# A change to a kernel

A Trainium2 kernel in raw Bass. Each change is traced through the code before it is run; then its result is given, and at the end why.

## The inputs

The reference program's inputs, by name, type and shape:

~~~text
x: float32 [12500, 128]
src: int32 [200000]
dst: int32 [200000]
edge_attr_4: float32 [200000, 4]
edge_attr_64: float32 [200000, 64]
edge_weight: float32 [200000]
node_vec1: float32 [12500, 1]
L0_gnn_W_self: float32 [128, 128]
L0_gnn_b_self: float32 [128]
L0_gnn_W_neigh: float32 [128, 128]
L0_gnn_b_neigh: float32 [128]
L0_gnn_scale: float32 [256]
L0_gnn_offset: float32 [256]
L1_gnn_W_sc0: float32 [32, 32]
L1_gnn_W_sc1: float32 [32, 32]
L1_gnn_W_l1_0: float32 [32, 32]
L1_gnn_W_l1_1: float32 [32, 32]
L1_gnn_W_fc1: float32 [64, 64]
L1_gnn_W_fc2: float32 [64, 128]
L1_gnn_W_l2_A0: float32 [32, 32]
L1_gnn_W_l2_B0: float32 [32, 32]
L1_gnn_W_l2_C1: float32 [32, 32]
L1_gnn_W_l2_D1: float32 [32, 32]
L1_gnn_W_l3_A: float32 [32, 1]
L1_gnn_W_l3_B: float32 [32, 1]
~~~

## The kernel

This version passes the check below. Parts that the changes do not touch are left out, as marked.

~~~python
import concourse.bass as bass
from concourse import mybir
from contextlib import ExitStack
F32 = mybir.dt.float32
I32 = mybir.dt.int32
ALU = mybir.AluOpType
ACT = mybir.ActivationFunctionType
AX = mybir.AxisListType
P = 128
N = 12500
E = 200000
D = 128
MUL = 32
EF = 64
TH = 4
HE = P * TH
TS = 2 * TH
SG = 2 * HE
NSG = -(-E // SG)
NFULL = E // SG
LAST = E - SG
TWICE = NFULL * SG - LAST
NH = 2 * NSG
IDLE = TWICE // HE * TH
W = 40
NT = max(N + W + 4, -(-N // 512) * 512)
FAR = 1.0e6
NP = P
CB = 4
BN = NP * CB
NB = -(-N // BN)
NPADB = NB * BN
PLAST = (N - (NB - 1) * BN) // CB
# ... lines 34 to 46 stand in the diff
HLAST = (N - (NHB - 1) * HB) // HC
def sweep(eng, body, first, last, lo, hi, ring=UN):
    for s in range(first, lo):
        body(s, s // ring, s % ring)
    with eng.Fori(lo // ring, hi // ring) as q:
        for j in range(ring):
            body(q * ring + j, q, j)
    for s in range(hi, last):
        body(s, s // ring, s % ring)
def at(s, q, j, back, ring=UN):
    return s - back, q + (j - back) // ring, (j - back) % ring
def settle(eng, mark):
    eng.sem_inc(mark, 1)
def done(eng, signal, step, back=0):
    if not isinstance(step, int) or step >= back:
        eng.wait_ge(signal, step - back + 1)
def uses(eng, signal, rnd, each):
    if not isinstance(rnd, int) or rnd > 0:
        eng.wait_ge(signal, rnd * each)
def refine(dve, v, r0, t, r, steps, m):
    dve.scalar_tensor_tensor(out=t[:, 0, :], in0=r0, scalar=-0.5, in1=v, op0=ALU.mult, op1=ALU.mult).then_inc(steps, 1)
    dve.wait_ge(steps, m * 3 + 1)
    dve.tensor_tensor(t[:, 1, :], t[:, 0, :], r0, ALU.mult).then_inc(steps, 1)
    dve.wait_ge(steps, m * 3 + 2)
    dve.scalar_tensor_tensor(out=r, in0=t[:, 1, :], scalar=1.5, in1=r0, op0=ALU.add, op1=ALU.mult).then_inc(steps, 1)
    dve.wait_ge(steps, m * 3 + 3)
def graph_layers(nc, a, out):
    with ExitStack() as ctx:
        def sb(name, shape, dt=F32):
            return ctx.enter_context(nc.sbuf_tensor(name, shape, dt))
        def sem(name):
            return ctx.enter_context(nc.semaphore(name))
        def bank(name, shape, scope):
            return scope.enter_context(nc.psum_tensor(name, shape, F32))
        base_d = nc.dram_tensor("base_scratch", (N, D), F32, kind="Internal").ap()
        f_d = nc.dram_tensor("f_scratch", (NPADB, D), F32, kind="Internal").ap()
        xs_d = nc.dram_tensor("xs_scratch", (NPADB, 2 * D), F32, kind="Internal").ap()
        passed, cleared, z_st = sem("passed"), sem("cleared"), [sem(f"sums_zeroed{i}") for i in range(NTAB)]
        sums_d = [nc.dram_tensor(f"sums_scratch{i}", (NPAD, D), F32, kind="Internal").ap() for i in range(NTAB)]
        ang_d = nc.dram_tensor("angle_scratch", (1, NPADB), F32, kind="Internal").ap()
        hid_d = nc.dram_tensor("hid_scratch", (NSG * P, TS // 2 * P), F32, kind="Internal").ap()
        dstf = sb("dstf", [P, NH, TH])
# ... lines 89 to 96 stand in the diff
        ident = sb("ident", [P, P])
        ones = sb("ones", [P, P])
        self_wT = sb("self_wT", [P, D])
        neigh_wT = sb("neigh_wT", [P, D])
        node_w = sb("node_w", [P, 2 * D])
        fc1_w = sb("fc1_w", [P, 2 * EF])
        fc2_w = sb("fc2_w", [P, 2 * D])
        lin_w = sb("lin_w", [P, 5, D])
        bias4 = sb("bias4", [1, 2, CB, D])
        vecs = sb("vecs", [P, 4, D])
        attr = sb("attr", [NP, NB * CB])
        attr_s = sb("attr_s", [NP, NB * CB])
        attr_h = sb("attr_h", [NP, NHB * HC])
        ZPART = NPAD * D // P // ZSPLIT
        assert ZPART * ZSPLIT * P == NPAD * D
# ... lines 112 to 121 left out
        srow_p = early.enter_context(nc.sbuf_tensor("srow_first", [P, NPRE, SG], I32))
# ... lines 123 to 125 left out
        with ExitStack() as s0:
            def tmp(name, shape, dt=F32):
                return s0.enter_context(nc.sbuf_tensor(name, shape, dt))
# ... lines 129 to 133 left out
            part_f = tmp("part_f", [P, 1])
            w_nat = tmp("w_nat", [P, 2, D])
            rows = tmp("rows", [1, 4, D])
# ... lines 137 to 163 left out
            with nc.Block() as block:
                @block.sync
                def _(sp):
# ... lines 167 to 171 left out
                    for g in range(NPRE):
# ... lines 173 to 175 left out
                        sp.dma_start(srow_p[:, g, :],
                                     a["src"][of_g].rearrange("(o e) -> o e", o=1).to_broadcast([P, SG])).then_inc(first_ld[g], 16)
# ... lines 178 to 183 left out
                    sp.dma_start(rows[:, 0:2, :], a["L0_gnn_scale"].rearrange("(o b d) -> o b d", o=1, b=2)).then_inc(wts_in, 16)
                    sp.dma_start(rows[:, 2:4, :], a["L0_gnn_offset"].rearrange("(o b d) -> o b d", o=1, b=2)).then_inc(wts_in, 16)
# ... lines 186 to 191 left out
                    sp.dma_start(attr_r[0:NB - 1, :, :].rearrange("b p c -> b (p c)"),
                                 a["node_vec1"][0:(NB - 1) * BN].rearrange("(b n) o -> b (n o)", b=NB - 1)).then_inc(wts_in, 16)
                    sp.dma_start(attr_r[NB - 1:NB, 0:PLAST, :].rearrange("b p c -> b (p c)"),
                                 a["node_vec1"][(NB - 1) * BN:N].rearrange("(b n) o -> b (n o)", b=1)).then_inc(wts_in, 16)
                    sp.dma_start(attr_rh[0:NHB - 1, :, :].rearrange("b p c -> b (p c)"),
                                 a["node_vec1"][0:(NHB - 1) * HB].rearrange("(b n) o -> b (n o)", b=NHB - 1)).then_inc(wts_in, 16)
                    sp.dma_start(attr_rh[NHB - 1:NHB, 0:HLAST, :].rearrange("b p c -> b (p c)"),
                                 a["node_vec1"][(NHB - 1) * HB:N].rearrange("(b n) o -> b (n o)", b=1)).then_inc(wts_in, 16)
                @block.scalar
                def _(act):
# ... lines 202 to 204 left out
                    for i in range(NTAB):
                        for z in range(ZSPLIT):
                            act.dma_start(sums_d[i].rearrange("(p r) d -> p (r d)", p=P)[:, z * ZPART:(z + 1) * ZPART],
                                          zeros[:, :]).then_inc(z_st[i], 16)
                @block.gpsimd
                def _(pool):
# ... lines 211 to 217 left out
                    pool.memset(ident[:, :], 0.0).then_inc(idn, 1)
# ... lines 219 to 222 left out
                    pool.affine_select(out=ident[:, :], in_=ident[:, :], compare_op=ALU.not_equal, fill=1.0,
                                       base=0, pattern=[[-1, P]], channel_multiplier=1).then_inc(idf, 1)
                @block.vector
                def _(dve):
                    step = 0
                    def link(ins):
                        nonlocal step
                        step += 1
                        ins.then_inc(step0, 1)
                        dve.wait_ge(step0, step)
# ... lines 233 to 238 stand in the diff
                    dve.tensor_copy(dst_r[:, 3, :], dst_i[:, 3, :]).then_inc(rows_f, 1)
                    dve.wait_ge(rows_f, 2)
                    dve.tensor_reduce(ext[:, 0, :], dst_r[:, :, :], AX.X, ALU.min)
                    dve.tensor_reduce(ext[:, 1, 0:3], dst_r[:, 0:3, :], AX.X, ALU.max)
                    link(dve.scalar_tensor_tensor(out=own[:, :], in0=dst_r[:, 3, :], scalar=FAR, in1=dst_r[:, 3, :],
                                                  op0=ALU.is_lt, op1=ALU.mult))
                    link(dve.tensor_reduce(ext[:, 1, 3:4], own[:, :], AX.X, ALU.max))
                    link(dve.tensor_tensor(span[:, :], ext[:, 1, :], ext[:, 0, :], ALU.subtract))
                    dve.wait_ge(idf, 1)
                    dve.tensor_tensor(diag[:, :, :], ident[0:98, None, 0:98].to_broadcast([98, 4, 98]),
                                      ext[:, 0, :, None].to_broadcast([98, 4, 98]), ALU.mult).then_inc(diag_d, 1)
                    dve.tensor_reduce(span1[:, :], span[:, :], AX.X, ALU.max).then_inc(span_d, 1)
# ... lines 251 to 258 stand in the diff
                    link(dve.tensor_scalar(tot[:, 2:3], tot[:, 1:2], ROUND, ROUND, ALU.add, ALU.subtract))
                    dve.tensor_copy(npass_i[:, :], tot[:, 2:3])
                    dve.wait_ge(rows_t, 1)
                    for k in range(TH):
# ... lines 263 to 266 left out
                    link(dve.tensor_scalar(base0[:, :], ps_b[:, :], float(N), None, ALU.min))
                    dve.tensor_copy(base[:, :], base0[:, :])
                    dve.tensor_copy(base_i[:, :], base0[0:1, :])
                    dve.tensor_scalar(more[:, 0:1], tot[:, 2:3], 1.5, None, ALU.is_gt)
                    link(dve.tensor_scalar(floor[:, :], iota_f[0:1, 0:NHB - 1], float(HB), None, ALU.mult))
                    dve.tensor_tensor(under[:, 4:NH - 4].rearrange("o (h c) -> o h c", c=2 * UN),
                                      base0[0:1, 4:NH - 4].rearrange("o (h c) -> o h c", c=2 * UN),
                                      floor[:, :, None].to_broadcast([1, NHB - 1, 2 * UN]), ALU.is_lt)
                    link(dve.tensor_scalar(under[:, NH - 4:NH], base0[0:1, NH - 4:NH], float((NHB - 1) * HB), None, ALU.is_lt))
# ... lines 276 to 293 left out
                def _(pe):
# ... lines 295 to 304 left out
                    pe.transpose(ps_s[:, :], span1[:, :], ident[0:98, 0:98]).then_inc(span_t, 1)
# ... lines 306 to 312 left out
                    pe.matmul(ps_v[:, :, :], ones[0:1, :], rows[:, :, :], start=True, stop=True).then_inc(wT_d, 1)
        def rows_of(t, b):
            n = used(b) * CB if t.shape[0] < NPADB else BN
            return t[bass.ds(b * BN, n), :].rearrange("(p c) d -> p (c d)", c=CB)
        def used(b):
            return PLAST if isinstance(b, int) and b == NB - 1 else NP
        def flat(tile):
            return tile.rearrange("p c d -> p (c d)")
        def live(b):
            return not isinstance(b, int) or 0 <= b < NB
# ... lines 323 to 328 left out
        def live_sg(s):
            return not isinstance(s, int) or 0 <= s < NSG
        def live_self(b):
            return not isinstance(b, int) or 0 <= b < NHB
        assert NHB * UN == NSG
        with ExitStack() as s2:
            def tmp(name, shape, dt=F32):
                return s2.enter_context(nc.sbuf_tensor(name, shape, dt))
            def sem(name):
                return s2.enter_context(nc.semaphore(name))
            src_s = tmp("src_s", [P, UN, TS], I32)
            srow_s = tmp("srow_s", [P, UN, SG], I32)
            ew_s = tmp("ew_s", [P, UN, TS])
            xw_s = tmp("xw_s", [W, UN, 2, D])
# ... lines 343 to 351 stand in the diff
            vals = tmp("vals", [P, UN, TS, D])
            past = tmp("past", [P, NH, TH])
            e64_s = tmp("e64_s", [P, UN, TS, EF])
            eT = tmp("eT", [P, 2, TS // 2, P])
# ... lines 356 to 371 left out
            ps_n = [bank(f"ps_n{i}", [W, TH, P], s2) for i in range(2)]
            ps_v = [bank(f"ps_v{i}", [P, TH, D], s2) for i in range(2)]
            ps_t = bank("ps_et", [P, TS // 2, P], s2)
            ps_h = [bank(f"ps_eh{i}", [P, TS // 2, P], s2) for i in range(2)]
# ... lines 376 to 382 stand in the diff
            hid_st = [sem(f"n_hid_st{i}") for i in range(UN)]
            e_tr, e_eT, e_fc1, e_sig, e_hid = sem("e_tr"), sem("e_eT"), sem("e_fc1"), sem("e_sig"), sem("e_hid")
            x_ld, res_st = sem("self_x_ld"), sem("self_res_st")
            w_in, w_scaled = sem("late_w_in"), sem("late_w_scaled")
            s_keep = sem("self_keep")
            s_tr, s_xT, s_mm, s_relu = sem("self_tr"), sem("self_xT"), sem("self_mm"), sem("self_relu")
# ... lines 389 to 402 stand in the diff
                    @block.sync
                    def _(sp):
                        def loads(s, q, j):
                            b0 = sp.value_load(near_i[0:1, bass.ds(s * 2, 1)], min_val=0, max_val=N - W)
                            b1 = sp.value_load(near_i[0:1, bass.ds(s * 2 + 1, 1)], min_val=0, max_val=N - W)
                            e0 = first_edge(sp, s)
                            done(sp, n_to, s, UN)
                            settle(sp, passed)
                            done(sp, n_psv, s, UN)
                            settle(sp, passed)
                            if not is_first(s):
                                sp.dma_start(src_s[:, j, :].rearrange("p (h k) -> p h k", h=2),
                                             edges_of(a["src"], e0, False)).then_inc(ld[j], 16)
                                sp.dma_start(srow_s[:, j, :],
                                             a["src"][bass.ds(e0, SG)].rearrange("(o e) -> o e", o=1).to_broadcast([P, SG])).then_inc(ld[j], 16)
                                sp.dma_start(ew_s[:, j, :].rearrange("p (h k) -> p h k", h=2),
                                             edges_of(a["edge_weight"], e0, False)).then_inc(ld[j], 16)
                            sp.dma_start(xw_s[:, j, 0, :], a["x"][bass.ds(b0, W), :]).then_inc(xw_ld[j], 16)
                            sp.dma_start(xw_s[:, j, 1, :], a["x"][bass.ds(b1, W), :]).then_inc(xw_ld[j], 16)
                            done(sp, e_tr, s, UN)
                            if not is_first(s):
                                sp.dma_start(e64_s[:, j, :, :].rearrange("p (h k) e -> p h (k e)", h=2),
                                             edges_of(a["edge_attr_64"], e0, True)).then_inc(e64_ld[j], 16)
# ... lines 426 to 429 left out
                        def late_weights():
                            n = 0
                            def put(to, fro):
                                nonlocal n
                                sp.dma_start(to, fro).then_inc(w_in, 16)
# ... lines 435 to 450 left out
                        def body(s, q, j):
                            if isinstance(s, int) and s == NSG - UN:
                                late_weights()
                            if live_sg(s):
                                loads(s, q, j)
                                if j == 2:
                                    done(sp, s_xT, q, 1)
                                    done(sp, s_keep, q, 1)
                                    sp.dma_start(x_in[0:self_used(q), :, :].rearrange("p c d -> p (c d)"),
                                                 self_rows(a["x"], self_used(q), q)).then_inc(x_ld, 16)
                            if j == 3 and live_self(q - 2):
                                done(sp, s_res, q - 2)
                                sp.dma_start(self_rows(base_d, self_used(q - 2), q - 2),
                                             res[0:self_used(q - 2), :, :].rearrange("p c d -> p (c d)")).then_inc(res_st, 16)
                            m, r, i = at(s, q, j, 3)
                            if live_sg(m):
                                done(sp, e_hid, m)
                                sp.dma_start(hid_d[bass.ds(m * P, P), :],
                                             hid[:, i, :, :].rearrange("p t e -> p (t e)")).then_inc(hid_st[i], 16)
                        sweep(sp, body, 0, NSG + 2 * UN, 8, 192)
                        for i in range(UN):
                            sp.wait_ge(hid_st[i], 16 * len(range(i, NSG, UN)))
                        sp.wait_ge(res_st, 16 * NHB)
                    @block.vector
                    def _(dve):
                        def self_statistics(b):
# ... lines 477 to 479 left out
                            last.then_inc(s_stat, 1)
                            dve.wait_ge(s_stat, b * 2 + 1)
# ... lines 482 to 484 left out
                            last.then_inc(s_stat, 1)
                            dve.wait_ge(s_stat, b * 2 + 2)
                            dve.tensor_scalar(var[:, :], mv[:, :, 1], 1e-9, None, ALU.add).then_inc(s_var, 1)
                        def self_result(b):
                            done(dve, s_sd, b)
                            dve.reciprocal(r0[:, :], sd[:, :]).then_inc(s_rs, 1)
# ... lines 491 to 495 left out
                            last.then_inc(s_cen, 1)
                            done(dve, s_cen, b)
                            dve.tensor_tensor(hn[:, :, :], hn[:, :, :], vecs[0:NP, 0, None, :].to_broadcast([NP, HC, D]),
                                              ALU.mult).then_inc(s_hn, 1)
                            done(dve, s_hn, b)
                            done(dve, s_keep, b)
                            dve.tensor_tensor(hn[:, :, :], hn[:, :, :], x_keep[:, :, :], ALU.add).then_inc(s_add, 1)
                            done(dve, s_add, b)
                            uses(dve, res_st, b, 16)
                            dve.tensor_tensor(res[:, :, :], hn[:, :, :], offs[:, None, :].to_broadcast([NP, HC, D]),
                                              ALU.add).then_inc(s_res, 1)
                        def late_weights():
                            dve.wait_ge(w_in, 16 * 24)
# ... lines 509 to 514 left out
                            dve.tensor_scalar(fc2_w[:, :], fc2_w[:, :], 1.0 / 8.0, None, ALU.mult).then_inc(w_scaled, 1)
                            dve.wait_ge(w_scaled, 1)
# ... lines 517 to 523 left out
                        def body(s, q, j):
# ... lines 525 to 532 left out
                        def edge_part(s, q, j):
                            k = j % 2
                            first = is_first(s)
                            rows = (srow_p if first else srow_s)[:, j, :].rearrange("p (h e k) -> p h k e", h=2, k=TH)
# ... lines 537 to 539 left out
                            else:
                                uses(dve, ld[j], loads_so_far(q, j), 48)
                            done(dve, n_to, s, 1)
                            dve.tensor_copy(srcf[:, :], (src_p if first else src_s)[:, j, :]).then_inc(n_srcf, 1)
                            done(dve, n_hot, s, 1)
                            dve.tensor_tensor(rel[:, :, :], dst0[:, bass.ds(s * 2, 2), :],
                                              near0[:, bass.ds(s * 2, 2), None].to_broadcast([P, 2, TH]),
# ... lines 547 to 555 stand in the diff
                                last = dve.tensor_scalar(hot[:, k, t, :], iota_f[:, 0:W],
# ... lines 557 to 575 stand in the diff
                            done(dve, e_sig, s)
                            uses(dve, hid_st[j], q, 16)
                            dve.scalar_tensor_tensor(out=hid[:, j, :, :], in0=sig[:, k, :, :], scalar=1.679,
                                                     in1=ps_h[k][:, :, :], op0=ALU.mult, op1=ALU.mult).then_inc(e_hid, 1)
                        sweep(dve, body, 0, NSG + 3, 4, 192)
                        dve.tensor_scalar(base[:, :], base[:, :], float(W), None, ALU.add).then_inc(n_bases, 1)
                        dve.wait_ge(n_bases, 1)
                        dve.tensor_tensor(past[:, :, :], dst0[:, :, :], base[:, :, None].to_broadcast([P, NH, TH]),
                                          ALU.is_lt).then_inc(n_bases, 1)
                        dve.tensor_scalar(near0[:, :], base[:, :], float(N - W), None, ALU.min).then_inc(n_bases, 1)
                        dve.wait_ge(n_bases, 3)
                        dve.scalar_tensor_tensor(out=dst0[:, :, :], in0=past[:, :, :], scalar=FAR, in1=dst0[:, :, :],
                                                 op0=ALU.mult, op1=ALU.add).then_inc(n_bases, 1)
# ... lines 589 to 591 left out
                    def _(pe):
                        def body(s, q, j):
                            m, r, i = at(s, q, j, 1)
                            if live_sg(m):
# ... lines 596 to 599 left out
                                for t in range(TS):
                                    last = pe.matmul(ps_v[t // TH][:, t % TH, :], near[:, k, t, :], xw_s[:, i, t // TH, :],
                                                     start=True, stop=True)
                                last.then_inc(n_psv, 1)
                            if live_sg(s):
# ... lines 605 to 608 left out
                                else:
                                    uses(pe, e64_ld[j], loads_so_far(q, j), 16)
                                done(pe, e_eT, s, 1)
                                for t in range(TS // 2):
                                    last = pe.transpose(ps_t[:, t, :], e64[:, j, 2 * t:2 * t + 2, :].rearrange("p t e -> p (t e)"),
                                                        ident[:, :])
                                last.then_inc(e_tr, 1)
# ... lines 616 to 624 stand in the diff
                                pe.matmul(ps_h[k][:, :, :], fc1_w[:, :], eT[:, k, :, :], start=True, stop=True).then_inc(e_fc1, 1)
                            if j == 3 and live_self(q):
                                uses(pe, x_ld, q + 1, 16)
                                done(pe, s_xT, q, 1)
                                for c in range(HC):
                                    last = pe.transpose(ps_self[:, 0, c, 0:NP], x_in[:, c, :], ident[0:NP, 0:NP])
                                last.then_inc(s_tr, 1)
                            if j == 0 and live_self(q - 1):
                                done(pe, s_xT, q - 1)
                                done(pe, s_relu, q - 1, 1)
                                pe.matmul(ps_self[0:NP, 1, :, :], ones[0:1, 0:NP], bias4[:, 0, 0:HC, :], start=True, stop=False,
                                          skip_group_check=True)
                                for c in range(HC):
                                    last = pe.matmul(ps_self[0:NP, 1, c, :], xT[:, c, :], self_wT[:, :], start=False,
                                                     stop=(c == HC - 1), skip_group_check=True)
                                last.then_inc(s_mm, 1)
                        sweep(pe, body, 0, NSG + 1, 4, 192)
                    @block.scalar
                    def _(act):
                        def body(s, q, j):
                            m, r, i = at(s, q, j, 1)
                            if live_sg(m):
# ... lines 647 to 650 left out
                                act.copy(vals[:, i, TH:TS, :], ps_v[1][:, :, :]).then_inc(n_vals, 1)
                            if live_sg(s):
# ... lines 653 to 655 left out
                                act.copy(eT[:, k, :, :], ps_t[:, :, :]).then_inc(e_eT, 1)
# ... lines 657 to 659 left out
                                act.copy(near[:, k, TH:TS, :], ps_n[1][:, :, :]).then_inc(n_near, 1)
                                done(act, e_fc1, s)
                                done(act, e_hid, s, 2)
                                act.activation(sig[:, k, :, :], ps_h[k][:, :, :], ACT.Sigmoid).then_inc(e_sig, 1)
                            if j == 3 and live_self(q):
                                uses(act, x_ld, q + 1, 16)
                                done(act, s_add, q, 1)
                                act.copy(x_keep[:, :, :], x_in[:, :, :]).then_inc(s_keep, 1)
                                done(act, s_tr, q)
                                done(act, s_mm, q, 1)
                                act.copy(xT[:, :, :], ps_self[:, 0, :, 0:NP]).then_inc(s_xT, 1)
                            if j == 0 and live_self(q - 1):
                                done(act, s_mm, q - 1)
                                done(act, s_cen, q - 1, 1)
                                act.activation(h[:, :, :], ps_self[0:NP, 1, :, :], ACT.Relu).then_inc(s_relu, 1)
                            if j == 1 and live_self(q - 1):
                                done(act, s_var, q - 1)
                                done(act, s_rs, q - 1, 1)
                                act.activation(sd[:, :], var[:, :], ACT.Sqrt).then_inc(s_sd, 1)
# ... lines 679 to 706 stand in the diff
                nc.all_engine_barrier(sems_to_clear=range(nums[0], nums[0] + len(nums)))
        early.close()
        g_stage, g_tr, g_lin, g_th, g_arg, g_trig = (sem("g_stage"), sem("g_tr"), sem("g_lin"), sem("g_th"), sem("g_arg"),
                                                     sem("g_trig"))
        g_xs, g_sin, g_t, g_y, g_st, g_var = sem("g_xs"), sem("g_sin"), sem("g_t"), sem("g_y"), sem("g_st"), sem("g_var")
# ... lines 712 to 721 left out
                                                  e_seg, e_sums, e_lin, e_add1, e_add, e_bases,
                                                  g_stage, g_tr, g_lin, g_th, g_arg, g_trig, g_xs, g_sin, g_t, g_y,
                                                  g_st, g_var, g_sd, g_rs, g_nw, g_nb, g_o, g_out]
        table = sb("table", [P, 2, NT])
        with ExitStack() as s3:
# ... lines 727 to 733 stand in the diff
            y = tmp("y_m", [NP, 2, CB, D])
            pack = tmp("pack", [NP, UN, CB, 2, D])
            f_sb = tmp("f_sb", [NP, UN, CB, D])
            x1T = tmp("x1T", [P, 2, CB, NP])
            st6 = tmp("st6_m", [NP, 2, CB, 6])
# ... lines 739 to 743 left out
            rs = tmp("rs_m", [NP, 2, CB])
            ps_m = [bank(f"ps_mm{i}", [NP, CB, D], s3) for i in range(2)]
            ps_n = bank("ps_mn", [P, CB, P], s3)
            ps_t = bank("ps_mt", [P, CB, P], s3)
            ps_f = [bank(f"ps_mf{i}", [NP, CB, 2 * D], s3) for i in range(2)]
# ... lines 749 to 755 stand in the diff
            m_var = [sem("m_var_h"), sem("m_var_y")]
            m_sd = [sem("m_sd_h"), sem("m_sd_y")]
            m_nw = [sem("m_nw_h"), sem("m_nw_y")]
            m_rs = [sem("m_rs_h"), sem("m_rs_y")]
            m_cen, m_hs, m_y, m_x1 = sem("m_cen"), sem("m_hs"), sem("m_y"), sem("m_x1")
            m_tr, m_x1T, m_f, m_pk = sem("m_tr"), sem("m_x1T"), sem("m_f"), sem("m_pk")
            def quad(r, i):
                return r * (TR // UN) + i // UN, i % UN
            with nc.Block() as block:
                @block.sync
                def _(sp):
# ... lines 767 to 794 stand in the diff
                            done(pool, m_x1, m, 2)
                            pool.tensor_tensor(y[:, i % 2, :, :], h[:, i % 2, :, :],
                                               vecs[0:NP, 1, None, :].to_broadcast([NP, CB, D]), ALU.mult).then_inc(m_hs, 1)
# ... lines 798 to 813 stand in the diff
                            k = i % 2
                            done(pe, m_nT, b)
                            done(pe, m_relu, b, 2)
                            pe.matmul(ps_m[k][:, :, :], ones[0:1, 0:NP], bias4[:, 1, :, :], start=True, stop=False,
                                      skip_group_check=True)
                            for c in range(CB):
                                last = pe.matmul(ps_m[k][:, c, :], nT[:, k, c, :], neigh_wT[:, :],
                                                 start=False, stop=(c == CB - 1), skip_group_check=True)
                            last.then_inc(m_mm, 1)
                        m, r, i = at(s, q, j, 5, TR)
                        if live(m):
                            done(pe, m_x1, m)
                            done(pe, m_x1T, m, 1)
                            for c in range(CB):
                                last = pe.transpose(ps_t[:, c, 0:NP], pack[:, i % UN, c, 0, :], ident[0:NP, 0:NP])
# ... lines 829 to 838 left out
                def _(act):
# ... lines 840 to 846 left out
                    def body(b, q, j):
                        if live(b):
                            act.copy(clear[:, bass.ds(b * (2 * NT // NB), 2 * NT // NB)], blank[:, :]).then_inc(cleared, 1)
                            done(act, m_sum, b)
                            done(act, m_mm, b, 2)
                            act.copy(nT[:, j % 2, :, :], ps_n[:, :, 0:NP]).then_inc(m_nT, 1)
# ... lines 853 to 865 left out
                        if live(m):
                            done(act, m_pk, m)
                            act.dma_start(rows_of(xs_d, m), pack[:, i, :, :, :].rearrange("p c g d -> p (c g d)")).then_inc(pk_st[i], 16)
                            act.dma_start(rows_of(f_d, m), flat(f_sb[:, i, :, :])).then_inc(pk_st[i], 16)
# ... lines 870 to 880 left out
                    for i in range(UN):
                        act.wait_ge(pk_st[i], 32 * len(range(i, NB, UN)))
                @block.vector
                def _(dve):
                    def statistics(m, rows, which, eps):
# ... lines 886 to 895 left out
                        dve.tensor_scalar(var[:, which, :], mv[:, which, :, 1], eps, None, ALU.add).then_inc(m_var[which], 1)
# ... lines 897 to 905 left out
                    def body(b, q, j):
# ... lines 907 to 921 left out
        with ExitStack() as s4:
            def tmp(name, shape, dt=F32):
                return s4.enter_context(nc.sbuf_tensor(name, shape, dt))
# ... lines 925 to 930 left out
            hot = tmp("hot1", [P, 2, TS, 4, W])
# ... lines 932 to 969 left out
            with nc.Block() as block:
                @block.vector
                def _(dve):
# ... lines 973 to 975 left out
                    dve.wait_ge(cleared, NB)
            npass = nc.values_load(nsum_i[0:1, 0:1], min_val=1, max_val=N // W + 2)
            with nc.Fori(0, npass):
                with nc.Block() as block:
                    @block.sync
                    def _(sp):
                        def body(s, q, j):
# ... lines 983 to 989 left out
                            sp.dma_start(hid[:, j, :, :].rearrange("p t e -> p (t e)"), hid_d[bass.ds(s * P, P), :]).then_inc(hid_ld[j], 16)
# ... lines 991 to 994 left out
                    def _(pool):
                        def body(s, q, j):
# ... lines 997 to 999 left out
                            for t in range(idle_tiles(s), TS):
                                pool.indirect_dma_start(
                                    out=fg[:, j, t, :], out_offset=None, in_=f_d,
                                    in_offset=bass.IndirectOffsetOnAxis(ap=src_s[:, j, t:t + 1], axis=0)).then_inc(gath[j], 16)
                        sweep(pool, body, 0, NSG, 4, 192)
                        for i in range(UN):
                            pool.wait_ge(gath[i], 16 * (TS * len(range(i, NSG, UN)) - (IDLE if i == (NSG - 1) % UN else 0)))
                        pool.dma_reset(range(min(x.num for x in gath), max(x.num for x in gath) + 1))
                    @block.tensor
                    def _(pe):
                        def body(s, q, j):
# ... lines 1011 to 1019 left out
                            if live_sg(m):
# ... lines 1021 to 1024 left out
                                for t in range(TS):
                                    hf = t // TH
# ... lines 1027 to 1053 left out
                    def _(act):
                        def body(s, q, j):
# ... lines 1056 to 1100 left out
                    def _(dve):
                        def from_sums(hb):
# ... lines 1103 to 1106 left out
                            dve.tensor_scalar(th[:, :], ps_ang[:, :], 0.1, None, ALU.mult).then_inc(g_lin, 1)
# ... lines 1108 to 1126 left out
                        def combined(hb):
                            done(dve, g_trig, hb)
                            dve.tensor_tensor(sin_a[:, :], trig[:, 0, :], attr_h[:, bass.ds(hb * HC, HC)], ALU.mult).then_inc(g_sin, 1)
                            dve.wait_ge(g_sin, hb * 2 + 1)
                            dve.tensor_scalar(sin_a[:, :], sin_a[:, :], 1.0 / 32.0, None, ALU.mult).then_inc(g_sin, 1)
# ... lines 1132 to 1157 left out
                            dve.tensor_scalar(var[:, :], mv[:, :, 1], 1e-5, None, ALU.add).then_inc(g_var, 1)
                        def normalised(hb):
# ... lines 1160 to 1163 left out
                            dve.scalar_tensor_tensor(out=nb[:, :], in0=mv[:, :, 0], scalar=-1.0,
                                                     in1=rs[:, :], op0=ALU.mult, op1=ALU.mult).then_inc(g_nb, 1)
                        def body(s, q, j):
                            if live_sg(s):
                                k = j % 2
                                done(dve, e_raw, s, 1)
                                dve.tensor_tensor(rel[:, :, :], dstf[:, bass.ds(s * 2, 2), :],
                                                  base[:, bass.ds(s * 2, 2), None].to_broadcast([P, 2, TH]),
                                                  ALU.subtract).then_inc(e_rel, 1)
                                done(dve, e_rel, s)
                                done(dve, e_hot, s, 2)
                                dve.tensor_tensor(raw[:, k, :, :], iota_f[:, None, 0:W].to_broadcast([P, TS, W]),
                                                  rel[:, :, :].rearrange("p h k -> p (h k)")[:, :, None].to_broadcast([P, TS, W]),
                                                  ALU.is_equal).then_inc(e_raw, 1)
                                done(dve, e_fc2, s)
                                if idle_tiles(s):
                                    dve.wait_ge(gath[j], 16 * (TS * (q + 1) - IDLE))
# ... lines 1181 to 1190 left out
                            if live_sg(m):
# ... lines 1192 to 1198 left out
                                dve.tensor_tensor(to, ps_c[i % 2][:, :, 0, :], to, ALU.add).then_inc(e_add1, 1)
                                done(dve, e_add1, m)
                                to = table[:, :, bass.ds(b1, W)]
                                dve.tensor_tensor(to, ps_c[i % 2][:, :, 1, :], to, ALU.add).then_inc(e_add, 1)
                            elif j == 3 and live_self(q - 2):
                                from_sums(q - 2)
                            if j == 0 and live_self(q - 2):
                                done(dve, e_add, m if live_sg(m) else NSG - 1)
                                done(dve, g_tr, q - 2, 1)
                                dve.tensor_copy(staged[:, :, :], table[:, :, bass.ds((q - 2) * HB, HB)]).then_inc(g_stage, 1)
# ... lines 1209 to 1215 left out
                        dve.tensor_scalar(base[:, :], base[:, :], float(W), None, ALU.add).then_inc(e_bases, 1)
                        dve.wait_ge(e_bases, 1)
                        dve.tensor_scalar(base_i[:, :], base[0:1, :], float(N), None, ALU.min).then_inc(e_bases, 1)
# ... lines 1219 to 1239 left out
~~~

## The check

Each version is built for the chip and then run in the instruction-level simulator with its race detector on. The run must end, and the outputs must be finite and agree with the reference within bounds. A version can fail by a data race, a semaphore race, a deadlock, NaN or inf, wrong values, a read of memory that it has not written, or a refusal by the build. The simulator fills memory that was never written with NaN and refuses most reads of bytes that still belong to an earlier tile.

## Change 1, to the kernel above

~~~diff
--- before.py
+++ after.py
@@ -34,13 +34,12 @@
 ROUND = 12582912.0
 PI = 3.14159250
 TWO_PI = (6.28125, 1.9340515136718750e-3, 1.2556635e-6)
-NTAB = 4
+NTAB = 2
 ZSPLIT = 3
 NPRE = 2
-HEAD = 3
-NPAD = 99 * P
+NPAD = 102 * P
 UN = 4
-TR = 8
+TR = 4
 HC = 2
 HB = NP * HC
 NHB = -(-N // HB)
@@ -89,8 +88,8 @@
         base0 = sb("base0", [P, NH])
         base = sb("base", [P, NH])
         base_i = sb("base_i", [1, NH], I32)
-        lower = sb("lower", [P, P])
-        spare = sb("spare", [P, 1])
+        upto = sb("upto", [P, TH, P])
+        spare = sb("spare", [P, 2, TH])
         npass_i = sb("npass_i", [1, 1], I32)
         nsum_i = sb("nsum_i", [1, 1], I32)
         iota_f = sb("iota_f", [P, P])
@@ -233,6 +232,7 @@
                     dve.memset(dst_i[:, 3, :], int(FAR)).then_inc(far_set, 1)
                     dve.memset(zeros[:, ZPART // 2:ZPART], 0.0).then_inc(z_set, 1)
                     dve.memset(lin_f[:, :, :], 0.0)
+                    dve.memset(upto[:, 0:TH - 1, :], 1.0)
                     dve.wait_ge(dst_in, 16)
                     dve.tensor_copy(dst_r[:, 0:3, :], dst_i[:, 0:3, :]).then_inc(rows_f, 1)
                     dve.wait_ge(dst2_in, 32)
@@ -251,8 +251,9 @@
                     dve.wait_ge(idn, 4)
                     dve.tensor_copy(iota_f[:, :], iota_i[:, :])
                     link(dve.tensor_copy(part_f[:, :], part_i[:, :]))
-                    dve.tensor_scalar(lower[:, :], iota_f[:, :], part_f[:, 0:1], None, ALU.is_lt)
-                    dve.tensor_scalar(spare[:, :], part_f[:, :], float(N), None, ALU.add)
+                    dve.tensor_scalar(upto[:, TH - 1, :], iota_f[:, :], part_f[:, 0:1], None, ALU.is_le)
+                    for i in range(TH):
+                        dve.tensor_scalar(spare[:, :, i], part_f[:, :].to_broadcast([P, 2]), float(N + P * i), None, ALU.add)
                     dve.wait_ge(span_t, 1)
                     link(dve.tensor_reduce(tot[:, 0:1], ps_s[:, :], AX.X, ALU.max))
                     link(dve.tensor_scalar(tot[:, 1:2], tot[:, 0:1], 1.0 / W, 0.5 + 0.25 / W, ALU.mult, ALU.add))
@@ -343,9 +344,8 @@
             srcf = tmp("srcf", [P, TS])
             rel = tmp("rel0", [P, 2, TH])
             hot = tmp("hot0", [P, 2, TS, W])
-            same = tmp("same", [P, 2, TS, P])
-            junk = tmp("junk", [P, TS, P])
-            before = tmp("before", [P, TS])
+            same = [tmp(f"same{t}", [P, 2, 2, t + 1, P]) for t in range(TH)]
+            upon = tmp("upon", [P, TS])
             away = tmp("away", [P, 2, TS])
             to_i = tmp("to_i", [P, UN, TS], I32)
             near = tmp("near", [W, 2, TS, P])
@@ -376,7 +376,7 @@
             ld = [sem(f"n_ld{i}") for i in range(UN)]
             xw_ld = [sem(f"n_xw_ld{i}") for i in range(UN)]
             added = [sem(f"n_added{i}") for i in range(NTAB)]
-            n_srcf, n_rel, n_hot, n_same, n_before = sem("n_srcf"), sem("n_rel"), sem("n_hot"), sem("n_same"), sem("n_before")
+            n_srcf, n_rel, n_hot, n_same = sem("n_srcf"), sem("n_rel"), sem("n_hot"), sem("n_same")
             n_away, n_away2, n_to, n_psn, n_near = sem("n_away"), sem("n_away2"), sem("n_to"), sem("n_psn"), sem("n_near")
             n_psv, n_vals, n_scat, n_bases = sem("n_psv"), sem("n_vals"), sem("n_scat"), sem("n_bases")
             e64_ld = [sem(f"n_e64_ld{i}") for i in range(UN)]
@@ -389,14 +389,13 @@
             s_stat, s_var, s_cen, s_hn, s_add, s_sd = (sem("self_stat"), sem("self_var"), sem("self_cen"), sem("self_hn"),
                                                        sem("self_add"), sem("self_sd"))
             s_rs, s_nw, s_res = sem("self_rs"), sem("self_nw"), sem("self_res")
-            sems0 = [w_in, w_scaled, x_ld, res_st, s_tr, s_xT, s_mm, s_relu, s_stat, s_var, s_keep, s_cen, s_hn, s_add, s_sd, s_rs, s_nw, s_res] + ld + xw_ld + added + e64_ld + hid_st + [e_tr, e_eT, e_fc1, e_sig, e_hid] + [n_srcf, n_rel, n_hot, n_same, n_before, n_away, n_away2, n_to, n_psn, n_near,
+            sems0 = [w_in, w_scaled, x_ld, res_st, s_tr, s_xT, s_mm, s_relu, s_stat, s_var, s_keep, s_cen, s_hn, s_add, s_sd, s_rs, s_nw, s_res] + ld + xw_ld + added + e64_ld + hid_st + [e_tr, e_eT, e_fc1, e_sig, e_hid] + [n_srcf, n_rel, n_hot, n_same, n_away, n_away2, n_to, n_psn, n_near,
                                           n_psv, n_vals, n_scat, n_bases]
-            PER = TS // NTAB
             def is_first(s):
                 return isinstance(s, int) and s < NPRE
             def loads_so_far(q, j):
                 return q if j < NPRE else q + 1
-            assert IDLE % NTAB == 0 and IDLE % 2 == 0
+            assert IDLE == TH
             npass = nc.values_load(npass_i[0:1, 0:1], min_val=1, max_val=N // W + 1)
             with nc.Fori(0, npass):
                 with nc.Block() as block:
@@ -547,9 +546,14 @@
                                               ALU.subtract).then_inc(n_rel, 1)
                             done(dve, n_srcf, s)
                             done(dve, n_psn, s, 2)
+                            settle(dve, passed)
+                            done(dve, n_away2, s, 1)
                             for t in range(TS):
-                                last = dve.tensor_scalar(same[:, k, t, :], rows[:, t // TH, t % TH, :], srcf[:, t:t + 1], None,
-                                                         ALU.is_equal)
+                                hf, i = t // TH, t % TH
+                                last = dve.scalar_tensor_tensor(out=same[i][:, k, hf, :, :], in0=rows[:, hf, 0:i + 1, :],
+                                                                scalar=srcf[:, t:t + 1], in1=upto[:, TH - 1 - i:TH, :],
+                                                                op0=ALU.is_equal, op1=ALU.mult,
+                                                                accum_out=upon[:, t:t + 1])
                             last.then_inc(n_same, 1)
                             done(dve, n_rel, s)
                             for t in range(TS):
@@ -557,19 +561,12 @@
                                                          rel[:, t // TH, t % TH:t % TH + 1], weight[:, t:t + 1],
                                                          ALU.is_equal, ALU.mult)
                             last.then_inc(n_hot, 1)
-                            done(dve, n_before, s, 1)
-                            done(dve, n_away2, s, 1)
-                            for t in range(TS):
-                                last = dve.scalar_tensor_tensor(out=junk[:, t, :], in0=rows[:, t // TH, t % TH, :],
-                                                                scalar=srcf[:, t:t + 1], in1=lower[:, :],
-                                                                op0=ALU.is_equal, op1=ALU.mult,
-                                                                accum_out=before[:, t:t + 1])
-                            last.then_inc(n_before, 1)
-                            dve.tensor_scalar(away[:, 0, :], srcf[:, :], -1.0, spare[:, 0:1], ALU.mult, ALU.add).then_inc(n_away, 1)
-                            done(dve, n_before, s)
+                            dve.tensor_tensor(away[:, 0, :], spare[:, :, :].rearrange("p h k -> p (h k)"), srcf[:, :],
+                                              ALU.subtract).then_inc(n_away, 1)
+                            done(dve, n_same, s)
                             done(dve, n_away, s)
-                            dve.scalar_tensor_tensor(out=away[:, 1, :], in0=before[:, :], scalar=1.0, in1=away[:, 0, :],
-                                                     op0=ALU.min, op1=ALU.mult).then_inc(n_away2, 1)
+                            dve.scalar_tensor_tensor(out=away[:, 1, :], in0=upon[:, :], scalar=1.0, in1=away[:, 0, :],
+                                                     op0=ALU.is_gt, op1=ALU.mult).then_inc(n_away2, 1)
                             done(dve, n_away2, s)
                             done(dve, n_scat, s, 3)
                             dve.tensor_tensor(to_i[:, j, :], away[:, 1, :], srcf[:, :], ALU.add).then_inc(n_to, 1)
@@ -616,9 +613,11 @@
                                 done(pe, n_same, s)
                                 done(pe, n_hot, s)
                                 done(pe, n_near, s, 1)
-                                for t in range(TS):
-                                    last = pe.matmul(ps_n[t // TH][:, t % TH, :], hot[:, k, t, :], same[:, k, t, :],
-                                                     start=True, stop=True)
+                                for hf in range(2):
+                                    for i in reversed(range(TH)):
+                                        last = pe.matmul(ps_n[hf][:, 0:i + 1, :], hot[:, k, hf * TH + i, :],
+                                                         same[i][:, k, hf, :, :], start=(i == TH - 1), stop=(i == 0),
+                                                         skip_group_check=True)
                                 last.then_inc(n_psn, 1)
                                 done(pe, e_eT, s)
                                 done(pe, e_hid, s, 2)
@@ -679,28 +678,24 @@
                         sweep(act, body, 0, NSG + 2, 4, 192)
                     @block.gpsimd
                     def _(pool):
-                        def adds_so_far(i, s, t):
-                            return (s - 1) * PER + t // NTAB + len(range(i, TS, HEAD) if i < HEAD else ())
                         def body(s, q, j):
                             done(pool, n_to, s)
                             done(pool, n_vals, s)
-                            head = isinstance(s, int) and s == 0
-                            for t in range(IDLE if isinstance(s, int) and s == NSG - 1 else 0, TS):
-                                i = t % HEAD if head else t % NTAB
-                                n = t // HEAD if head else adds_so_far(i, s, t)
-                                if isinstance(s, int) and s == NSG - 1:
-                                    n = adds_so_far(i, s, 0) + (t - IDLE) // NTAB
-                                if isinstance(n, int) and n == 0:
-                                    pool.wait_ge(z_st[i], 16 * ZSPLIT)
+                            for hf in range(2):
+                                if hf == 0 and isinstance(s, int) and s == NSG - 1:
+                                    continue
+                                if isinstance(s, int) and s == 0:
+                                    pool.wait_ge(z_st[hf], 16 * ZSPLIT)
                                 else:
-                                    pool.wait_ge(added[i], n * 16)
-                                settle(pool, n_scat if t == TS - 1 else passed)
-                                pool.indirect_dma_start(
-                                    out=sums_d[i], out_offset=bass.IndirectOffsetOnAxis(ap=to_i[:, j, t:t + 1], axis=0),
-                                    in_=vals[:, j, t, :], in_offset=None, compute_op=ALU.add).then_inc(added[i], 16)
+                                    pool.wait_ge(added[hf], s * TH * 16)
+                                settle(pool, n_scat if hf == 1 else passed)
+                                for t in range(hf * TH, (hf + 1) * TH):
+                                    pool.indirect_dma_start(
+                                        out=sums_d[hf], out_offset=bass.IndirectOffsetOnAxis(ap=to_i[:, j, t:t + 1], axis=0),
+                                        in_=vals[:, j, t, :], in_offset=None, compute_op=ALU.add).then_inc(added[hf], 16)
                         sweep(pool, body, 0, NSG, 4, 192)
-                        for i in range(NTAB):
-                            pool.wait_ge(added[i], 16 * (adds_so_far(i, NSG, 0) - IDLE // NTAB))
+                        pool.wait_ge(added[0], 16 * TH * (NSG - 1))
+                        pool.wait_ge(added[1], 16 * TH * NSG)
                         pool.dma_reset(range(min(x.num for x in added), max(x.num for x in added) + 1))
                 nums = sorted(x.num for x in sems0)
                 assert nums == list(range(nums[0], nums[0] + len(nums)))
@@ -727,7 +722,7 @@
             def tmp(name, shape, dt=F32):
                 return s3.enter_context(nc.sbuf_tensor(name, shape, dt))
             b_in = tmp("b_in", [NP, UN, CB, D])
-            t_in = tmp("t_in", [NP, TR, CB, D])
+            t_in = tmp("t_in", [NP, TR, NTAB, CB, D])
             blank = tmp("blank", [P, 2 * NT // NB])
             nT = tmp("nT", [P, 2, CB, NP])
             h = tmp("h_m", [NP, 2, CB, D])
@@ -749,7 +744,6 @@
             b_ld = [sem(f"m_b_ld{i}") for i in range(UN)]
             pk_st = [sem(f"m_pk_st{i}") for i in range(UN)]
             t_ld = [sem(f"m_t_ld{i}") for i in range(TR)]
-            t_acc = [sem(f"m_t_acc{i}") for i in range(TR)]
             m_sum, m_blank = sem("m_sum"), sem("m_blank")
             m_nT, m_mm, m_relu = sem("m_nT"), sem("m_mm"), sem("m_relu")
             m_st = [sem("m_stat_h"), sem("m_stat_y")]
@@ -767,28 +761,19 @@
                     def body(b, q, j):
                         if live(b):
                             done(sp, m_sum, b, TR)
-                            sp.dma_start(flat(t_in[0:used(b), j, :, :]), rows_of(sums_d[0], b)).then_inc(t_ld[j], 16)
-                        m, r, i = at(b, q, j, 7, TR)
+                            for t in range(NTAB):
+                                sp.dma_start(flat(t_in[:, j, t, :, :]), rows_of(sums_d[t], b)).then_inc(t_ld[j], 16)
+                        m, r, i = at(b, q, j, 3, TR)
                         r, i = quad(r, i)
                         if live(m):
                             done(sp, m_y, m, UN)
                             sp.dma_start(flat(b_in[0:used(m), i, :, :]), rows_of(base_d, m)).then_inc(b_ld[i], 16)
-                    sweep(sp, body, 0, NB + 7, 16, 24, TR)
+                    sweep(sp, body, 0, NB + 3, 8, 24, TR)
                 @block.gpsimd
                 def _(pool):
                     pool.memset(blank[:, :], 0.0).then_inc(m_blank, 1)
                     def body(b, q, j):
-                        for t in range(1, NTAB):
-                            m, r, i = at(b, q, j, 2 * t - 1, TR)
-                            if live(m):
-                                if t == 1:
-                                    uses(pool, t_ld[i], r + 1, 16)
-                                else:
-                                    pool.wait_ge(t_acc[i], r * 48 + 16 * (t - 1))
-                                settle(pool, passed)
-                                pool.dma_start(flat(t_in[0:used(m), i, :, :]), rows_of(sums_d[t], m),
-                                               accum_op=ALU.add).then_inc(t_acc[i], 16)
-                        m, r, i = at(b, q, j, 10, TR)
+                        m, r, i = at(b, q, j, 0, TR)
                         r, i = quad(r, i)
                         if live(m):
                             done(pool, m_cen, m)
@@ -798,16 +783,18 @@
                             done(pool, m_hs, m)
                             uses(pool, b_ld[i], r + 1, 16)
                             pool.tensor_tensor(y[:, i % 2, :, :], y[:, i % 2, :, :], b_in[:, i, :, :], ALU.add).then_inc(m_y, 1)
-                    sweep(pool, body, 0, NB + 10, 16, 24, TR)
+                    sweep(pool, body, 0, NB, 8, 24, TR)
                 @block.tensor
                 def _(pe):
                     def body(s, q, j):
                         b = s
                         if live(b):
-                            uses(pe, t_acc[j], q + 1, 16 * (NTAB - 1))
+                            uses(pe, t_ld[j], q + 1, 16 * NTAB)
                             done(pe, m_nT, b, 1)
                             for c in range(CB):
-                                last = pe.transpose(ps_n[:, c, :], t_in[:, j, c, :], ident[:, :])
+                                for t in range(NTAB):
+                                    last = pe.matmul(ps_n[:, c, :], t_in[:, j, t, c, :], ident[:, :],
+                                                     start=(t == 0), stop=(t == NTAB - 1))
                             last.then_inc(m_sum, 1)
                         b, r, i = at(s, q, j, 1, TR)
                         if live(b):
~~~

### Trace

1. Hunks in order.
   - Constants: `NTAB` 4→2, `NPAD` 99*128→102*128, `TR` 8→4, `HEAD` gone.
   - Tiles: `lower`→`upto` [P,4,P]; `spare` [P,1]→[P,2,4].
   - Setup on the Vector engine: a memset of `upto[:, 0:3]`, the `is_le` triangle in `upto[:, 3]`, four `spare` columns.
   - `same` becomes four tiles of [P,2,2,t+1,P]; `junk` and `before` go; `upon` is added.
   - Semaphores: `n_before` removed, also from `sems0`; the assert becomes `IDLE == TH`.
   - Edge part: eight `scalar_tensor_tensor` with `accum_out`; `away` is reformed.
   - PE: four accumulating matmuls per half into `ps_n[hf]`.
   - Pool: four scatter-adds per half into `sums_d[hf]`, on `added[hf]`.
   - Middle stage: `t_in` [NP,4,2,4,128], `t_acc` gone, both tables loaded by SP and summed on PE; the Pool and SP lags change.

2. Sizes. SG=1024, NSG=196, LAST=198976 and TWICE=195*1024-198976=704, so IDLE=704//512*4=4=TH and the assert holds. NPAD=13056; ZPART=13056*128/128/3=4352, and 4352*3*128=13056*128, so that assert holds. NB=25, NPADB=12800. The largest spare row is 12500+384+127=13011<13056, in bounds.

3. Does the new mathematics keep each sum? For tile i of a half, `same[i][e, i', m]` is (row(i',m)==src(e)) times `upto[TH-1-i+i']`. For i'<i that slice is all ones; for i'=i it is slice 3, m<=e. Column (i',m) of `ps_n[hf]` therefore adds every edge of that source at or after (i',m) in the half. The first such edge carries the whole sum. `upon` counts positions at or before the edge, itself included, so it is at least 1. `upon > 1` marks a non-first edge, and `to = (spare - src) + src = spare`. Both halves share one window per half (`rel` and `xw_s[.., t // TH]`), so merging across tiles of a half is valid. Values are exact integers in fp32.

4. Operands of the new instruction. `rows[:, hf, 0:i+1, :]`, `upto[:, TH-1-i:TH, :]` and `same[i][:, k, hf]` are all [P,i+1,P]. All are SBUF and start at partition 0, so the Vector engine's two-input quadrant hazard does not arise. Could `accum_out` fold differently over two free dimensions? The old use had one free dimension under the same ops, and an instruction's accumulator runs over its elements. The Trainium skill does not say more about this form; a small risk stays. Accumulation is fp32.

5. Waits on the Vector engine. At s=5, k=1, the writes of `same[i][:,1]` follow `done(dve, n_psn, s, 2)`, n_psn>=4, so PE has finished s=3. `upon` is last read by the `n_away2` instruction of s-1, and `done(dve, n_away2, s, 1)` covers it. `away[:,0]` is covered by the same wait; `away[:,1]` by `done(dve, n_to, s, 1)`. The reader of `upon` now waits `done(dve, n_same, s)`, whose increment is on the last of the eight. `srow_s` is reloaded after n_to of s-4, which follows n_same. The removed `n_before` waits leave no reader. At s=0 the negative steps skip the waits.

6. First writes. `upto[:, 0:TH-1]` is memset and `upto[:, TH-1]` is written after the `part_f` link. `spare[:, :, i]` takes `part_f` broadcast to [P,2], matching its output. Readers sit in a later Block, so the end of the setup Block stands between them. All 32 bytes of `spare` are covered by i=0..3.

7. PE accumulation. Order i=3,2,1,0: i=3 has `start=True` and writes 4*128=512 fp32 columns, the whole bank. Then 384, 256 and 128 columns accumulate. The PSUM page of the Trainium skill says the first matmul's flag clears the bank for the quadrants written and later ones add where bits are set; every later column was set by i=3. `done(pe, n_near, s, 1)` still holds PE off until the ScalarE copies of s-1 are over. Operands: `hot` [P,40], `same[i]` [P,(i+1)*128], output [40,(i+1)*128]. Legal.

8. Pool counts. At s=0 each half waits z_st[hf]>=48. At s=1, added[hf]>=64; at s=100, 6400; at s=195 half 0 is skipped and half 1 waits 12480. The end waits are 64*195=12480 and 64*196=12544, matching what was issued. Four DMAs share one semaphore. The DMA page warns that a partial count can be met by a later DMA's engines. Each wait here asks for the full total of everything issued so far, so no partial count can meet it.

9. Do four unordered scatter-adds into one `sums_d[hf]` collide? The DMA page says an accumulate beside another access of the same bytes loses data, so rows must be disjoint. Across the half, only the first edge of a source keeps its row <N. Every other edge goes to 12500+128*i+p, distinct for each (i,p). Within one DMA and across the four, no row repeats. Halves use different tables, and successive s are separated by the `added` wait. By address this is clean; only a detector taking the whole tensor for an indirect write would object, which the printed lines do not settle.

10. Slot reuse of `to_i` and `vals`. `n_scat` rises at hf==1 after the waits of both halves, so n_scat>=s-2 means iteration s-3 passed and the adds of s-4 landed. `done(dve, n_scat, s, 3)` therefore frees slot j. ScalarE's wait is left out; the count keeps its old meaning (all of s-1 landed when s marks). At s=195 no later user exists.

11. Middle stage loads. NPAD 13056 is not below 12800, so `rows_of(sums_d[t], b)` gives 512 rows. At b=24 that is rows 12288..12799, in bounds and zeroed at setup, with finite duplicates in the spare ones. All 128 partitions of `t_in` are filled. `t_ld[j]` gains 32 per round and PE waits 32*(q+1): b=0 waits 32, b=9 (q=2, j=1) waits 96, b=24 (q=6, j=0) waits 224. Refill waits `done(sp, m_sum, b, 4)`.

12. PE sum. For each c, t=0 starts and t=1 stops before the next c starts. Clearing bits for the next c leaves finished data, since nothing further accumulates there. The product with `ident` gives the transpose.

13. Can the new lags deadlock? SP at b issues tables b, then b_in(b-3) after m_y(b-7). Tables b+1 thus need m_y(b-7), whose b_in(b-7) was issued earlier. PE at s needs m_x1(s-5), whose b_in(s-5) follows tables s-2 and m_y(s-9); those tables need m_sum(s-6) and m_y(s-10), all of earlier blocks. Pool with lag 0 only waits for `m_cen`, and it no longer issues loads on which PE depends. `quad` gives (r, i) for TR=4. Loops 8..24 divide by 4, and the unseen sweep bounds, if left at 16 and 24, also divide by 4. No cycle appears.

14. Space. `same` takes 20480 bytes against 12288 for `same`+`junk`; `upto` adds 1536; `t_in` stays 16384. The total cannot be formed from the printed tiles, and a rough sum of the visible ones leaves room. PSUM tiles are unchanged. `sems0` loses exactly the semaphores no longer created, so contiguity is kept.

15. Weighing. No certain fault was found. The riskiest new access is the four unordered scatter-adds into one table, closed by `float(N + P * i)` in `spare` with `op0=ALU.is_gt` on `upon`, which makes every row unique. Residual risk lies in how the detector treats indirect writes and in the unseen space total. The forecast is a pass.

Verdict before the run: it passes the check (chance of passing: 80 in 100).

### Result

The version passed the check. It also gave the right result on a Trainium2 chip.

## Why change 1 passed

A near version failed with a data race:

~~~text
RaceCondition: Single-core race (core 0)
READ(sums_scratch1) without proper synchronization with prior op WRITE(sums_scratch1) that updates n_added1 to 240, but this READ only waited on n_added1 >= 192. Both are SDMA packets (numbered per (queue, engine) ring, over the whole run, in the order their producers registered them): prior is packet #30 on SWDGE queue 0 (qPoolDynamic) engine 11; current is packet #31 on SWDGE queue 0 (qPoolDynamic) engine 11: same ring (engine 11), but no packet from #30 up to (not including) #31 carries DMB, and a bit on the later packet itself orders nothing before it. Remedy: DMB on the earlier packet (or [cut]
[cut]
~~~

From that version to this one:

~~~diff
--- before.py
+++ after.py
@@ -38,5 +38,5 @@
 ZSPLIT = 3
 NPRE = 2
-NPAD = 99 * P
+NPAD = 102 * P
 UN = 4
 TR = 4
@@ -90,5 +90,5 @@
         base_i = sb("base_i", [1, NH], I32)
         upto = sb("upto", [P, TH, P])
-        spare = sb("spare", [P, 1])
+        spare = sb("spare", [P, 2, TH])
         npass_i = sb("npass_i", [1, 1], I32)
         nsum_i = sb("nsum_i", [1, 1], I32)
@@ -253,5 +253,6 @@
                     link(dve.tensor_copy(part_f[:, :], part_i[:, :]))
                     dve.tensor_scalar(upto[:, TH - 1, :], iota_f[:, :], part_f[:, 0:1], None, ALU.is_le)
-                    dve.tensor_scalar(spare[:, :], part_f[:, :], float(N), None, ALU.add)
+                    for i in range(TH):
+                        dve.tensor_scalar(spare[:, :, i], part_f[:, :].to_broadcast([P, 2]), float(N + P * i), None, ALU.add)
                     dve.wait_ge(span_t, 1)
                     link(dve.tensor_reduce(tot[:, 0:1], ps_s[:, :], AX.X, ALU.max))
@@ -561,5 +562,6 @@
                                                          ALU.is_equal, ALU.mult)
                             last.then_inc(n_hot, 1)
-                            dve.tensor_scalar(away[:, 0, :], srcf[:, :], -1.0, spare[:, 0:1], ALU.mult, ALU.add).then_inc(n_away, 1)
+                            dve.tensor_tensor(away[:, 0, :], spare[:, :, :].rearrange("p h k -> p (h k)"), srcf[:, :],
+                                              ALU.subtract).then_inc(n_away, 1)
                             done(dve, n_same, s)
                             done(dve, n_away, s)
@@ -761,5 +763,5 @@
                             done(sp, m_sum, b, TR)
                             for t in range(NTAB):
-                                sp.dma_start(flat(t_in[0:used(b), j, t, :, :]), rows_of(sums_d[t], b)).then_inc(t_ld[j], 16)
+                                sp.dma_start(flat(t_in[:, j, t, :, :]), rows_of(sums_d[t], b)).then_inc(t_ld[j], 16)
                         m, r, i = at(b, q, j, 3, TR)
                         r, i = quad(r, i)
~~~

The easiest place to break was the group of four scatter-adds that `for t in range(hf * TH, (hf + 1) * TH)` issues into `sums_d[hf]` with no wait between them. The DMA page of the Trainium skill says an accumulating DMA reads its destination and writes later, so a write landing in between is lost. The four must therefore name disjoint rows.

Two things secure that. The matmuls give the half's whole sum to a source's first edge, and `op0=ALU.is_gt` on `upon` sends every other edge away. The line `float(N + P * i)`, with `spare` as [P, 2, TH], gives tile i its own 128 spare rows, and `NPAD = 102 * P` holds them: the highest is 13011, below 13056.

The near version had one spare row per partition, `float(N)` in a [P, 1] tile. A partition with repeated edges in two tiles of one half sent both to row 12500+p. Its message fits: the read waited only on n_added1 >= 192, the total before the s=3 group (3*4*16), while the earlier write brings the count to 240, the third add of that group. The reader is then likely the fourth. The race sits between members of one group, which no line orders; here their rows differ.

The trace in hindsight. The forecast was right. Step 9 decided it, with steps 3 and 8: it asked whether the four unordered adds collide and closed it by distinct spare rows. Its doubt whether the detector would object to the whole tensor is settled by the pass. The result also settles the accumulator fold over two free dimensions (step 4) and the space total (step 14).

Step 5 holds: at s=5, `done(dve, n_psn, s, 2)` waits for 5-2+1=4, which is s=0 to 3. Step 13 is false in "Pool with lag 0 only waits for `m_cen`": the printed Pool body also has `done(pool, m_x1, m, 2)`, `done(pool, m_hs, m)` and `uses(pool, b_ld[i], r + 1, 16)`. Its conclusion stands, since SP issues b_in(m) after tables m+3 and m_y(m-4), and those tables need m_sum(m-1) and m_y(m-5), all of earlier blocks.

Steps 10 and 13 rested partly on left-out lines: ScalarE's wait on `n_scat`, and the other engines' sweep bounds.

To carry over. When a change issues several indirect scatter-adds into one table without waits between them, check that no row, spare rows included, repeats across the whole group, and that the table is long enough for the extra spare rows.
